# A change to a kernel

A Trainium2 kernel in Tile. Each change is traced through the code before it is run; then its result is given, and at the end why.

## The reference

~~~python
import numpy as np
import jax
import jax.numpy as jnp
def _softmax(x, axis=-1):
    return jax.nn.softmax(x, axis=axis)
def _gelu(x):
    return jax.nn.gelu(x, approximate=True)
def _silu(x):
    return jax.nn.silu(x)
def _sigmoid(x):
    return jax.nn.sigmoid(x)
def _layernorm(x, axis=-1, eps=1e-5):
    m = jnp.mean(x, axis=axis, keepdims=True)
    v = jnp.var(x, axis=axis, keepdims=True)
    return (x - m) / jnp.sqrt(v + eps)
def _scatter_add(tgt, idx, src, axis=0):
    return tgt.at[idx].add(src)
def _segment_sum(src, seg, n):
    return jax.ops.segment_sum(src, seg, n)
kernel_name = 'mk_adj_ffn_d1_adj_512_3b07e3'
def setup_inputs(seed: int = 0):
    np.random.seed(seed)
    _w = jnp.asarray
    def _rec_inputs():
        import jax
        import jax.numpy as jnp
        _gk = jax.random.key(seed)
        x = -0.0005207 + 1.001 * jax.random.normal(jax.random.fold_in(_gk, 1), (4096, 512), jnp.float32)
        _w = (1.0 + jnp.arange(4096, dtype=jnp.float32)) ** -0.5
        _w = _w / _w.mean()
        _pij = jnp.clip(0.00390625 * _w[:, None] * _w[None, :], 0.0, 1.0)
        _a = jax.random.uniform(jax.random.fold_in(_gk, 2), (4096, 4096)) < _pij
        _af = _a.astype(jnp.float32)
        adj = _af
        return x, adj
    x, adj = _rec_inputs()
    def _L0_gnn_setup():
        import jax, jax.numpy as jnp
        import numpy as np
        N = 4096
        INPUT_DIM = 512
        KEY_DIM = 64
        OUT_DIM = 512
        N_HEADS = 8
        IDENTITY_BIAS = 0.01
        MASK_VAL = 1e+16
        def _xavier(key, shape, gain=np.sqrt(2.0)):
            std = gain * np.sqrt(2.0 / (shape[-2] + shape[-1]))
            return jax.random.normal(key, shape, dtype=jnp.float32) * np.float32(std)
        key = jax.random.key(seed)
        kx, ka, kk, kq, kv, ko = jax.random.split(key, 6)
        node_matrix = jax.random.normal(kx, (N, INPUT_DIM), dtype=jnp.float32)
        adjacency_matrix = jax.random.bernoulli(ka, 0.01, (N, N)).astype(jnp.float32)
        Wks = _xavier(kk, (N_HEADS, INPUT_DIM, KEY_DIM))
        Wqs = _xavier(kq, (N_HEADS, INPUT_DIM, KEY_DIM))
        Wvs = _xavier(kv, (N_HEADS, INPUT_DIM, KEY_DIM))
        Wo = _xavier(ko, (N_HEADS, KEY_DIM, OUT_DIM))
        return {'node_matrix': node_matrix, 'adjacency_matrix': adjacency_matrix, 'Wks': Wks, 'Wqs': Wqs, 'Wvs': Wvs, 'Wo': Wo}
    _L0_gnn_all = _L0_gnn_setup()
    _L0_gnn_in = {k: v for k, v in _L0_gnn_all.items() if k in ('Wks', 'Wqs', 'Wvs', 'Wo', )}
    del _L0_gnn_all
    def _L0_ffn_setup():
        import jax, jax.numpy as jnp
        import numpy as np
        B, T, D = (4, 2048, 512)
        E, H, K = (8, 512, 2)
        key = jax.random.key(seed)
        ks = jax.random.split(key, 8)
        s_in = 1.0 / np.sqrt(D)
        s_h = 1.0 / np.sqrt(H)
        return {'x': jax.random.normal(ks[0], (B, T, D), dtype=jnp.float32), 'Wg': jax.random.uniform(ks[1], (D, E), jnp.float32, -s_in, s_in), 'bg': jax.random.uniform(ks[2], (E,), jnp.float32, -s_in, s_in), 'W1': jax.random.uniform(ks[3], (E, D, H), jnp.float32, -s_in, s_in), 'b1': jax.random.uniform(ks[4], (E, H), jnp.float32, -s_in, s_in), 'W2': jax.random.uniform(ks[5], (E, H, H), jnp.float32, -s_h, s_h), 'b2': jax.random.uniform(ks[6], (E, H), jnp.float32, -s_h, s_h)}
    _L0_ffn_all = _L0_ffn_setup()
    _L0_ffn_in = {k: v for k, v in _L0_ffn_all.items() if k in ('Wg', 'bg', 'W1', 'b1', 'W2', 'b2', )}
    del _L0_ffn_all
    return {
        "x": x,
        "adj": adj,
        "L0_gnn_Wks": _L0_gnn_in["Wks"],
        "L0_gnn_Wqs": _L0_gnn_in["Wqs"],
        "L0_gnn_Wvs": _L0_gnn_in["Wvs"],
        "L0_gnn_Wo": _L0_gnn_in["Wo"],
        "L0_ffn_Wg": _L0_ffn_in["Wg"],
        "L0_ffn_bg": _L0_ffn_in["bg"],
        "L0_ffn_W1": _L0_ffn_in["W1"],
        "L0_ffn_b1": _L0_ffn_in["b1"],
        "L0_ffn_W2": _L0_ffn_in["W2"],
        "L0_ffn_b2": _L0_ffn_in["b2"],
    }
def reference(x, adj, L0_gnn_Wks, L0_gnn_Wqs, L0_gnn_Wvs, L0_gnn_Wo, L0_ffn_Wg, L0_ffn_bg, L0_ffn_W1, L0_ffn_b1, L0_ffn_W2, L0_ffn_b2):
    import jax
    import jax.numpy as jnp
    def _L0_gnn_ref(node_matrix, adjacency_matrix, Wks, Wqs, Wvs, Wo):
        import jax, jax.numpy as jnp
        import numpy as np
        N = 4096
        INPUT_DIM = 512
        KEY_DIM = 64
        OUT_DIM = 512
        N_HEADS = 8
        IDENTITY_BIAS = 0.01
        MASK_VAL = 1e+16
        def _xavier(key, shape, gain=np.sqrt(2.0)):
            std = gain * np.sqrt(2.0 / (shape[-2] + shape[-1]))
            return jax.random.normal(key, shape, dtype=jnp.float32) * np.float32(std)
        n = node_matrix.shape[0]
        kd = Wks.shape[-1]
        eye = jnp.eye(n, dtype=node_matrix.dtype)
        adj = jnp.maximum(adjacency_matrix, eye)
        q = jnp.einsum('nd,hdk->hnk', node_matrix, Wqs)
        k = jnp.einsum('nd,hdk->hnk', node_matrix, Wks)
        v = jnp.einsum('nd,hdk->hnk', node_matrix, Wvs)
        scores = jnp.einsum('hqk,hmk->hqm', q, k) * kd ** (-0.5)
        scores = scores + IDENTITY_BIAS * eye - MASK_VAL * (1.0 - adj)
        att = jax.nn.softmax(scores, axis=-1)
        return jnp.einsum('hqm,hmk,hko->qo', att, v, Wo)
    def _L0_ffn_ref(x, Wg, bg, W1, b1, W2, b2):
        import jax, jax.numpy as jnp
        import numpy as np
        B, T, D = (4, 2048, 512)
        E, H, K = (8, 512, 2)
        Bx, Tx, Dx = x.shape
        xf = x.reshape(-1, Dx)
        logits = xf @ Wg + bg
        topk_scores, topk_idx = jax.lax.top_k(logits, K)
        topk_w = jax.nn.softmax(topk_scores, axis=-1)
        h = jax.nn.gelu(jnp.einsum('nd,edh->neh', xf, W1) + b1, approximate=False)
        y = jnp.einsum('neh,ehf->nef', h, W2) + b2
        sel = jnp.take_along_axis(y, topk_idx[:, :, None], axis=1)
        out = jnp.sum(topk_w[:, :, None] * sel, axis=1)
        return out.reshape(Bx, Tx, -1)
    x = x + _L0_gnn_ref(_layernorm(x, axis=-1), adj, L0_gnn_Wks, L0_gnn_Wqs, L0_gnn_Wvs, L0_gnn_Wo)
    x = x + _L0_ffn_ref((_layernorm(x, axis=-1))[None], L0_ffn_Wg, L0_ffn_bg, L0_ffn_W1, L0_ffn_b1, L0_ffn_W2, L0_ffn_b2)[0]
    return x
~~~

## The kernel

This version passes the check below. Parts that the changes do not touch are left out, as marked.

~~~python
import math
from contextlib import ExitStack
import concourse.bass as bass
import concourse.tile as tile
from concourse import mybir
from concourse.bass import ts
from concourse.masks import make_identity
from concourse._compat import with_exitstack
F32 = mybir.dt.float32
BF16 = mybir.dt.bfloat16
I32 = mybir.dt.int32
AF = mybir.ActivationFunctionType
ALU = mybir.AluOpType
AX = mybir.AxisListType
PSUM = bass.MemoryType.PSUM
DRAM = bass.MemoryType.DRAM
P = 128
EPS = 1e-5
IDENTITY_BIAS = 0.01
MASK_VAL = 1e16
LISTED = [
    28, 20, 18, 16, 15, 14, 13, 13, 12, 12, 11, 11, 11, 10, 10, 10,
# ... lines 23 to 42 left out
):
    nc = tc.nc
    N, D = x.shape
    H, KD = Wo.shape[0], Wo.shape[1]
    E, _, HID = W1.shape
    DC = D // P
    HC = HID // P
    NT = N // P
    TB = 512
    NTB = N // TB
    TPB = TB // P
    NP = H * KD // P
    KV = 2 * H * KD
    SP, PE = mybir.EngineType.SP, mybir.EngineType.PE
    DIAG = math.exp(IDENTITY_BIAS)
    LOW, HIGH = 1e-25, 1e37
    R = N + P
    NB = (2 * N + E * (P - 1)) // P
    W = D + 4
    listed = [min(n, NT) for n in LISTED]
    at = [sum(listed[:i]) for i in range(NT + 1)]
    const = ctx.enter_context(tc.tile_pool(name="const", bufs=1))
    dram = ctx.enter_context(tc.tile_pool(name="dram", bufs=1, space=DRAM))
    qT_d = dram.tile([P, NP, N], F32, name="qT_d")
    kT_d = dram.tile([P, NP, N], F32, name="kT_d")
    kv_d = dram.tile([N + 1, KV], F32, name="kv_d")
    xs_d = dram.tile([E * R + P, W], F32, name="xs_d")
    adjT_rows = adjT.rearrange("i k q -> (i k) q")
    ident = const.tile([P, P], F32, name="ident")
    make_identity(nc, ident)
    ones = const.tile([P, P], BF16, name="ones")
    nc.vector.memset(ones, 1.0)
    below = const.tile([P, P], BF16, name="below")
    nc.gpsimd.affine_select(
        out=below, in_=ones, pattern=[[1, P]], compare_op=ALU.is_gt, fill=0.0,
        base=0, channel_multiplier=-1,
    )
    number = const.tile([P, 1], F32, name="number")
    nc.gpsimd.iota(number, pattern=[[0, 1]], base=0, channel_multiplier=1,
                   allow_small_or_imprecise_dtypes=True)
    key_of = const.tile([P, at[NT]], I32, name="key_of")
    mask_of = const.tile([P, at[NT]], I32, name="mask_of")
    longer = const.tile([P, NT], F32, name="longer")
    fine = const.tile([P, NT, 2], F32, name="fine")
    wo = const.tile([P, NP, D], F32, name="wo")
    Q4 = P // 4
    wg = const.tile([P, DC, Q4], F32, name="wg")
    nc.vector.memset(wg, 0.0)
    bg_sb = const.tile([P, E], F32, name="bg_sb")
    gather4 = const.tile([P, E], F32, name="gather4")
# ... lines 93 to 95 left out
    start_e = const.tile([P, E], F32, name="start_e")
    nc.gpsimd.iota(start_e, pattern=[[R, E]], base=0, channel_multiplier=0,
                   allow_small_or_imprecise_dtypes=True)
    before = const.tile([P, E, E], F32, name="before")
# ... lines 100 to 102 left out
    kth = const.tile([P, 2, E], F32, name="kth")
    nc.vector.memset(kth[:, 0], 0.0)
    nc.vector.memset(kth[:, 1], 1.0)
    ids = const.tile([P, NT], F32, name="ids")
    nc.gpsimd.iota(ids, pattern=[[P, NT]], base=0, channel_multiplier=1,
                   allow_small_or_imprecise_dtypes=True)
    count = const.tile([P, E], BF16, name="count")
    nc.vector.memset(count, 0.0)
    nth = const.tile([P, NB], F32, name="nth")
    nc.gpsimd.iota(nth, pattern=[[1, NB]], base=0, channel_multiplier=0,
                   allow_small_or_imprecise_dtypes=True)
    full = const.tile([P, NT], F32, name="full")
    nc.gpsimd.iota(full, pattern=[[P, NT]], base=0, channel_multiplier=0,
                   allow_small_or_imprecise_dtypes=True)
    first = const.tile([P, NB], F32, name="first")
    table = const.tile([1, 2 * NB + E], I32, name="table")
    redo = const.tile([1, 1], I32, name="redo")
    blank = const.tile([P, W], F32, name="blank")
    nc.vector.memset(blank, 0.0)
    nc.gpsimd.iota(blank[:, D : D + 1].bitcast(I32), pattern=[[0, 1]], base=N,
                   channel_multiplier=1)
    def mean_var(pool, mv, xin, name):
        stats = pool.tile([P, nc.vector.BN_STATS_DIM], F32, tag="stats", name=f"stats_{name}")
        nc.vector.bn_stats(stats, xin)
        nc.vector.bn_aggr(mv[:, :2], stats)
    def inverse_root(mv):
        m, v, r, t = (mv[:, :, j] for j in range(4))
        nc.vector.tensor_scalar_add(v, v, EPS)
        nc.vector.tensor_scalar(
            r.bitcast(I32), v.bitcast(I32), -0.5, float(0x5F3759DF), op0=ALU.mult, op1=ALU.add
        )
        for _ in range(3):
            nc.vector.scalar_tensor_tensor(t, r, -0.5, r, op0=ALU.mult, op1=ALU.mult)
            nc.vector.tensor_mul(t, t, v)
            nc.vector.scalar_tensor_tensor(r, t, 1.5, r, op0=ALU.add, op1=ALU.mult)
        nc.vector.scalar_tensor_tensor(t, m, -1.0, r, op0=ALU.mult, op1=ALU.mult)
    def normalize(dst, xin, mv):
        nc.scalar.activation(dst, xin, AF.Identity, bias=mv[:, 3:4], scale=mv[:, 2:3])
    def transposed(psum, dst, src, name, tag="pt"):
        pt = psum.tile([P, DC, P], F32, tag=tag, name=f"pt_{name}")
        for c in range(DC):
            nc.tensor.transpose(pt[:, c, :], src[:, ts(c, P)], ident)
        nc.scalar.copy(dst, pt)
    AHEAD = 9
    items = [(i, c) for i in range(NT) for c in range(-1, listed[i])]
    q_in, kv, mask = {}, {}, {}
    waiting = []
    def load_q(i):
        q_in[i] = qp.tile([P, NP, P], F32, tag="q", name=f"q_{i}")
        nc.sync.dma_start(out=q_in[i], in_=qT_d[:, :, ts(i, P)])
    def fetch(n):
        i, c = items[n]
        kv[n] = kvp.tile([P, KV], F32, tag="kv", name=f"kv_{i}_{c}")
        mask[n] = kvp.tile([P, P], F32, tag="mask", name=f"mask_{i}_{c}")
        if c < 0:
            nc.sync.dma_start(out=kv[n], in_=kv_d[ts(i, P), :])
            nc.sync.dma_start(out=mask[n], in_=adjT[i, ts(i, P), :])
            return
        s = slice(at[i] + c, at[i] + c + 1)
        for to, src, of in ((kv[n], kv_d, key_of), (mask[n], adjT_rows, mask_of)):
            nc.gpsimd.indirect_dma_start(
                out=to, out_offset=None, in_=src,
                in_offset=bass.IndirectOffsetOnAxis(ap=of[:, s], axis=0),
            )
        if waiting and n % 3 == 0:
            waiting.pop(0)[1]()
    C = N // P
    G = 4
    NX = C + 3
    CHUNK = 14
    ap_cm = tc.tile_pool(name="adjT", bufs=3, side="right")
    ap = ap_cm.__enter__()
    with tc.tile_pool(name="wqkv", bufs=1) as wp, tc.tile_pool(name="p1", bufs=3) as work, tc.tile_pool(
        name="p1b", bufs=2
    ) as block, tc.tile_pool(name="lists", bufs=2) as lp, tc.tile_pool(
        name="ps1t", bufs=2, space=PSUM
    ) as ps_t, tc.tile_pool(name="ps1", bufs=3, space=PSUM) as ps, tc.tile_pool(
        name="ps1a", bufs=1, space=PSUM
    ) as ps_a, tc.tile_pool(
        name="ps1l", bufs=2, space=PSUM
    ) as ps_l, tc.manual_schedule():
        w = {n: wp.tile([P, DC, H * KD], F32, name=f"w{n}") for n in "kvq"}
        xts = {}
        def load_x1(i):
            xts[i] = work.tile([P, D], F32, tag="xt", bufs=6, name=f"xt_{i}")
            nc.sync.dma_start(out=xts[i], in_=x[ts(i, P), :])
        for i in range(TPB):
            load_x1(i)
        for n, src, queue in (("k", Wks, nc.scalar), ("v", Wvs, nc.scalar), ("q", Wqs, nc.sync)):
            for c in range(DC):
                queue.dma_start(out=w[n][:, c], in_=src[ts(c, P), :])
        nc.sync.dma_start(
            out=wo, in_=Wo.rearrange("h k o -> (h k) o").rearrange("(c p) o -> p c o", p=P)
# ... lines 196 to 198 left out
        one_f = lp.tile([P, NT], F32, bufs=1, name="one_f")
        nc.vector.memset(one_f, 1.0)
        step = lp.tile([P, P], BF16, bufs=1, name="step")
        nc.gpsimd.affine_select(
            out=step, in_=ones, pattern=[[1, P]], compare_op=ALU.is_equal, fill=0.0,
            base=-1, channel_multiplier=-1,
        )
        other = lp.tile([P, NT], F32, bufs=1, name="other")
        part = lp.tile([P, NT], F32, bufs=1, name="part")
        nc.gpsimd.affine_select(
            out=other, in_=one_f, pattern=[[-P // NT, NT]], compare_op=ALU.is_ge,
            fill=0.0, base=0, channel_multiplier=1,
        )
        nc.gpsimd.affine_select(
            out=part, in_=one_f, pattern=[[P // NT, NT]], compare_op=ALU.is_gt,
            fill=0.0, base=P // NT, channel_multiplier=-1,
        )
        slots = lp.tile([P, max(listed) * P], F32, bufs=1, name="slots")
        nc.gpsimd.iota(slots, pattern=[[1, max(listed) * P]], base=0, channel_multiplier=0,
                       allow_small_or_imprecise_dtypes=True)
        slot_of = lp.tile([P, NT], F32, bufs=1, name="slot_of")
        nc.gpsimd.iota(slot_of, pattern=[[P, NT]], base=P, channel_multiplier=1,
                       allow_small_or_imprecise_dtypes=True)
        room = lp.tile([P, NT], F32, bufs=1, name="room")
        for i in range(NT):
            nc.gpsimd.memset(room[:, i : i + 1], float(listed[i] * P))
        again_c = lp.tile([P, G, C], F32, bufs=1, name="again_c")
        zero = lp.tile([1, KV], F32, bufs=1, name="zero")
        def list_constants():
            nc.vector.tensor_sub(step, ident, step)
            nc.vector.tensor_mul(other, other, part)
            nc.vector.tensor_scalar(other, other, -1.0, 1.0, op0=ALU.mult, op1=ALU.add)
            nc.vector.memset(again_c, 1.0)
            nc.vector.memset(again_c[:, :, 0:1], 0.0)
            nc.vector.memset(zero, 0.0)
            nc.sync.dma_start(out=kv_d[N : N + 1, :], in_=zero)
        adj_in, flags, base, row_x, started, rows_of = {}, {}, {}, {}, {}, {}
        def load_adj(i):
            adj_in[i] = ap.tile([P, C, P], F32, tag="a", name=f"adjT_{i}")
            nc.sync.dma_start(out=adj_in[i], in_=adjT[i, :N].rearrange("(p c) q -> p c q", c=C))
        def neighbours(i):
            g, j = divmod(i, G)
            if j == 0:
                flags[g] = lp.tile([P, G, C], F32, tag="flags", name=f"flags_{g}")
            nc.vector.tensor_reduce(flags[g][:, j, :], adj_in.pop(i), axis=AX.X, op=ALU.max)
        def count_1(g):
            f = flags.pop(g)
            nc.vector.tensor_mul(
                f, f, other[:, ts(g, G)].unsqueeze(2).to_broadcast([P, G, C])
            )
            upto = lp.tile([P, G, C], F32, tag="upto", name=f"upto_{g}")
# ... lines 250 to 253 left out
            x_g = lp.tile([P, G, NX], BF16, tag="x", name=f"x_{g}")
            nc.vector.tensor_copy(x_g[:, :, :C], upto)
            row_x[g] = x_g
        def count_2(g):
            x_g = row_x[g]
            pb = ps_a.tile([P, 2, G], F32, tag="a", name=f"pb_{g}")
            nc.tensor.matmul(pb[:, 0], below, x_g[:, :, C - 1], start=True, stop=True)
            nc.tensor.matmul(pb[:, 1], ones, x_g[:, :, C - 1], start=True, stop=True)
            base[g] = pb
        def count_3(g):
            x_g, pb = row_x[g], base[g]
            b = lp.tile([P, G], F32, tag="base", name=f"base_{g}")
            nc.vector.tensor_copy(b, pb[:, 0])
            nc.vector.tensor_tensor(longer[:, ts(g, G)], pb[:, 1], room[:, ts(g, G)], op=ALU.is_gt)
            most = lp.tile([P, G, NT], F32, tag="most", name=f"most_{g}")
# ... lines 269 to 272 left out
            hi = lp.tile([P, G], F32, tag="hi", name=f"hi_{g}")
            nc.vector.tensor_reduce(hi, most, axis=AX.X, op=ALU.add)
            lo = lp.tile([P, G], F32, tag="lo", name=f"lo_{g}")
            nc.vector.scalar_tensor_tensor(lo, hi, -float(P), b, op0=ALU.mult, op1=ALU.add)
# ... lines 277 to 280 left out
        def steps(g):
            pd = ps_a.tile([P, G, NX], F32, tag="a", name=f"pd_{g}")
            nc.tensor.matmul(pd, step, row_x[g], start=True, stop=True)
            x_g = lp.tile([P, G, NX], BF16, tag="dx", name=f"dx_{g}")
            nc.scalar.copy(x_g, pd)
            row_x[g] = x_g
        def begun(i):
            g, j = divmod(i, G)
            n = listed[i] * P
            started[i] = lp.tile([P, n], BF16, tag="started", name=f"started_{i}")
            nc.gpsimd.tensor_scalar(
                started[i], slots[:, :n], base[g][:, j : j + 1], None, op0=ALU.is_ge
            )
        def chunks(i):
            return [(t0, min(CHUNK, listed[i] - t0)) for t0 in range(0, listed[i], CHUNK)]
        def list_rows(i, k):
            g, j = divmod(i, G)
            t0, m = chunks(i)[k]
            pr = ps_l.tile([P, CHUNK, NX], F32, tag="l", name=f"pr_{i}_{t0}")
            for t in range(m):
                nc.tensor.matmul(
                    pr[:, t, :], started[i][:, ts(t0 + t, P)], row_x[g][:, j, :],
                    start=True, stop=True,
                )
            rows_of[i, k] = pr
        def list_keys(i, k):
            t0, m = chunks(i)[k]
            pr = rows_of.pop((i, k))
            within = lp.tile([P, m], F32, tag="within", name=f"within_{i}_{t0}")
            nc.vector.scalar_tensor_tensor(
# ... lines 311 to 314 left out
            past = lp.tile([P, m, C], F32, tag="past", name=f"past_{i}_{t0}")
# ... lines 316 to 319 left out
            key = lp.tile([P, m], F32, tag="key", name=f"key_{i}_{t0}")
            nc.vector.tensor_reduce(key, past, axis=AX.X, op=ALU.add)
            to = slice(at[i] + t0, at[i] + t0 + m)
            nc.vector.scalar_tensor_tensor(
                key, pr[:, :m, C + 2], float(C), key, op0=ALU.mult, op1=ALU.add
            )
            nc.vector.tensor_copy(key_of[:, to], key)
            nc.vector.tensor_scalar_add(mask_of[:, to], key, float(i * (N + 1)))
        mvs, xns, xTs = {}, {}, {}
        def tokens_1(i):
            b, t = divmod(i, TPB)
            if t == 0:
                mvs[b] = block.tile([P, TPB, 4], F32, tag="mv", name=f"mv_{b}")
            mean_var(work, mvs[b][:, t], xts[i], f"a{i}")
            if b == 0 and t == 0:
                inverse_root(mvs[b][:, :1])
            elif t == TPB - 1:
                inverse_root(mvs[b][:, int(b == 0) :])
        def tokens_2(i):
            b, t = divmod(i, TPB)
            xns[i] = work.tile([P, D], F32, tag="xn", name=f"xn_{i}")
            normalize(xns[i], xts.pop(i), mvs[b][:, t])
        def tokens_3(i):
            b, t = divmod(i, TPB)
            if t == 0:
                xTs[b] = block.tile([P, DC, TB], F32, tag="xT", name=f"xT_{b}")
            transposed(ps_t, xTs[b][:, :, ts(t, P)], xns.pop(i), f"a{i}")
        def lists_at(g, s):
            def rows(i):
                for k in range(len(chunks(i))):
                    list_rows(i, k)
                    if k:
                        list_keys(i, k - 1)
            def keys(i):
                list_keys(i, len(chunks(i)) - 1)
            i = g * G
            if s == 0:
# ... lines 357 to 380 left out
        def project_kv(b, t):
            i = b * TPB + t
            row = work.tile([P, 2, H * KD], F32, tag="kv", name=f"kv_{i}")
            for s, n in enumerate("kv"):
                pv = ps.tile([P, H * KD], F32, tag="mm", name=f"p{n}_{i}")
                for c in range(DC):
                    nc.tensor.matmul(
                        pv, xTs[b][:, c, ts(t, P)], w[n][:, c, :],
                        start=(c == 0), stop=(c == DC - 1),
                    )
                nc.scalar.copy(row[:, s], pv)
            nc.sync.dma_start(out=kv_d[ts(i, P), :], in_=row.rearrange("p s d -> p (s d)"))
        def project_q(b, p, qT):
            pq = ps.tile([P, TB], F32, tag="mm", name=f"pq_{b}_{p}")
            for c in range(DC):
                nc.tensor.matmul(
                    pq, w["q"][:, c, ts(p, P)], xTs[b][:, c, :],
                    start=(c == 0), stop=(c == DC - 1),
                )
            nc.scalar.mul(qT[:, p, :], pq, KD ** -0.5)
# ... lines 401 to 409 left out
            load_x1(TPB + t)
        list_constants()
        nc.sync.dma_start(out=out[N : N + P, :], in_=blank[:, :D])
        load_at = {13 * i // 8: i for i in range(NT)}
        lists_from = {13 * (g * G + G - 1) // 8 + 3: g for g in range(NTB)}
        for u in range(8 * NTB + 1):
            b, s = divmod(u, 8)
# ... lines 417 to 419 left out
            for k in range(8):
                if u - k in lists_from:
                    due += lists_at(lists_from[u - k], k)
            nxt = (b + 1) * TPB
            if b < NTB:
                if b + 1 < NTB:
                    if s < 4:
                        tokens_1(nxt + s)
                    else:
                        tokens_2(nxt + s - 4)
                        if b + 2 < NTB:
                            load_x1(nxt + TPB + s - 4)
                if s < 4:
                    project_kv(b, s)
                else:
                    if s == 4:
                        qT = block.tile([P, NP, TB], F32, tag="qT", name=f"qT_{b}")
                    project_q(b, s - 4, qT)
                    if s == 7:
                        nc.sync.dma_start(out=qT_d[:, :, ts(b, TB)], in_=qT)
                if b + 1 < NTB and s >= 4:
                    tokens_3(nxt + s - 4)
            if u - 2 in load_at:
                neighbours(load_at[u - 2])
                if load_at[u - 2] == NT - 1:
                    ap_cm.__exit__(None, None, None)
                    kv_cm = tc.tile_pool(name="kv", bufs=AHEAD + 1, side="right")
                    kvp = kv_cm.__enter__()
                    q_cm = tc.tile_pool(name="q", bufs=2, side="right")
                    qp = q_cm.__enter__()
                    load_q(0)
                    fetch(0)
            if u == 8 * NTB - 4:
                for n in range(1, AHEAD):
                    fetch(n)
            for f in due:
                f()
    def gate_0(pt, row):
        for c in range(DC):
            nc.tensor.transpose(pt[:, c, :], row[:, ts(c, P)], ident)
    def gate_1(i, xT, psum, tag):
        pg = psum.tile([P, P], F32, tag=tag, name=f"pg_{i}")
        for c in range(DC):
            nc.tensor.matmul(
                pg[c * Q4 : (c + 1) * Q4], wg[:, c, :], xT[:, c, :], start=True, stop=True,
                tile_position=(0, c * Q4),
            )
        return pg
    def gate_2(i, pg, pool):
        l4 = pool.tile([P, P], F32, tag="l4", name=f"l4_{i}")
        nc.scalar.copy(l4, pg)
        return l4
    def gate_3(i, l4, psum, tag):
        pl = psum.tile([P, E], F32, tag=tag, name=f"pl_{i}")
        nc.tensor.matmul(pl, l4, gather4, start=True, stop=True)
        return pl
    def route_1(m, l, pool, name):
        own = l.unsqueeze(3).to_broadcast([P, m, E, E])
        other = l.unsqueeze(2).to_broadcast([P, m, E, E])
        ahead = pool.tile([P, m, E, E], F32, tag="ahead", name=f"ahead_{name}")
        nc.vector.tensor_tensor(ahead, other, own, op=ALU.is_gt)
        same = pool.tile([P, m, E, E], F32, tag="same", name=f"same_{name}")
# ... lines 482 to 484 left out
        rank = pool.tile([P, m, E], F32, tag="rank", name=f"rank_{name}")
        nc.vector.tensor_reduce(rank, ahead, axis=AX.X, op=ALU.add)
        chosen = pool.tile([P, m, E], BF16, tag="chosen", name=f"chosen_{name}")
        nc.vector.tensor_single_scalar(chosen, rank, 2.0, op=ALU.is_lt)
        counts = pool.tile([P, m, E], BF16, tag="counts", name=f"counts_{name}")
        nc.vector.tensor_copy(counts, count.unsqueeze(1).to_broadcast([P, m, E]))
        if m > 1:
            more = pool.tile([P, E], F32, tag="chosen_m", name=f"chosen_m_{name}")
            nc.vector.tensor_reduce(
                more, chosen.rearrange("p m e -> p e m"), axis=AX.X, op=ALU.add
            )
            nc.vector.tensor_add(count, count, more)
        else:
            nc.vector.tensor_add(count, count, chosen[:, 0])
        return rank, chosen, counts
    def route_2(m, chosen, counts, psum, tag, name):
        pp = psum.tile([P, m, E], F32, tag=tag, name=f"pp_{name}")
        nc.tensor.matmul(pp, below, chosen, start=True, stop=False)
        for j in range(m - 1):
            nc.tensor.matmul(
                pp[:, j + 1 :], ones,
                chosen[:, j].unsqueeze(1).to_broadcast([P, m - 1 - j, E]),
                start=False, stop=False,
            )
        nc.tensor.matmul(pp, ones, counts, start=False, stop=True)
        return pp
    def route_3(m, l, rank, pp, rows, pool, name):
        place = pool.tile([P, m, E], F32, tag="place", name=f"place_{name}")
        nc.vector.tensor_add(place, pp, start_e.unsqueeze(1).to_broadcast([P, m, E]))
        is_k = pool.tile([P, m, 2, E], F32, tag="is_k", name=f"is_k_{name}")
# ... lines 515 to 518 left out
        part = pool.tile([P, m, 2, E], F32, tag="part", name=f"part_{name}")
        top = pool.tile([P, m, 2], F32, tag="top", name=f"top_{name}")
        nc.vector.tensor_mul(part, is_k, l.unsqueeze(2).to_broadcast([P, m, 2, E]))
        nc.vector.tensor_reduce(top, part, axis=AX.X, op=ALU.add)
        slot = pool.tile([P, m, 2], F32, tag="slot", name=f"slot_{name}")
        nc.vector.tensor_mul(is_k, is_k, place.unsqueeze(2).to_broadcast([P, m, 2, E]))
        nc.vector.tensor_reduce(slot, is_k, axis=AX.X, op=ALU.add)
        slot_i = pool.tile([P, m, 2], I32, tag="slot_i", name=f"slot_i_{name}")
        nc.vector.tensor_copy(slot_i, slot)
        less = pool.tile([P, m], F32, tag="less", name=f"less_{name}")
        nc.vector.tensor_sub(less, top[:, :, 1], top[:, :, 0])
        nc.scalar.activation(less, less, AF.Exp)
        more = pool.tile([P, m], F32, tag="more", name=f"more_{name}")
# ... lines 532 to 538 left out
    def route_4(rows, slot_i, j, k, at_once=False):
        s = nc.gpsimd.indirect_dma_start(
            out=xs_d, out_offset=bass.IndirectOffsetOnAxis(ap=slot_i[:, j, k : k + 1], axis=0),
            in_=rows[:, j, :], in_offset=None,
        )
        for t in scatters[: len(scatters) - at_once]:
            tc.declare_no_dep(s.ins, t.ins, reason="other rows")
        scatters.append(s)
    why = "computed from counts that sum to 2 N"
    def finish_routing(pool, psum, blank):
        pn = psum.tile([P, E], F32, name="pn")
        nc.tensor.matmul(pn, ones, count, start=True, stop=True)
        many = pool.tile([P, E], F32, name="many")
        nc.vector.tensor_copy(many, pn)
        more = pool.tile([P, E, NT], F32, name="more")
# ... lines 554 to 557 left out
        tiles_e = pool.tile([P, E], F32, name="tiles_e")
        nc.vector.tensor_reduce(tiles_e, more, axis=AX.X, op=ALU.add)
        none = pool.tile([P, E], F32, name="none")
        nc.vector.memset(none, 0.0)
        upto = pool.tile([P, E], F32, name="upto_e")
# ... lines 563 to 565 left out
        past = pool.tile([P, NB, E], F32, name="past_e")
# ... lines 567 to 570 left out
        expert = pool.tile([P, NB], F32, name="expert")
        nc.vector.tensor_reduce(expert, past, axis=AX.X, op=ALU.add)
        nc.vector.tensor_mul(past, past, tiles_e.unsqueeze(1).to_broadcast([P, NB, E]))
        nc.vector.tensor_reduce(first, past, axis=AX.X, op=ALU.add)
        nc.vector.tensor_sub(first, nth, first)
        nc.vector.tensor_scalar_mul(first, first, float(P))
# ... lines 577 to 583 left out
        nc.vector.tensor_copy(table[:, NB : 2 * NB], first[:1])
        nc.vector.tensor_copy(table[:, 2 * NB :], many[:1])
        nc.vector.tensor_add(first, first, number.to_broadcast([P, NB]))
        nc.sync.dma_start(out=xs_d[E * R : E * R + P, :], in_=blank)
        for e in range(E):
            last = nc.values_load(
                table[:, 2 * NB + e : 2 * NB + e + 1], engines=(SP,), min_val=e * R,
                max_val=e * R + N, skip_runtime_bounds_check_because=why,
            )
            s = nc.sync.dma_start(out=xs_d[bass.ds(last, P), :], in_=blank)
            for t in scatters:
                tc.declare_no_dep(s.ins, t.ins, reason="other rows")
            scatters.append(s)
    w1_cm = tc.tile_pool(name="w1", bufs=1)
    w1p = w1_cm.__enter__()
    w1 = w1p.tile([P, E, DC, HID], F32, name="w1")
    GROUPS = [4] * (NT // 4 - 1) + [2, 1, 1]
    with tc.tile_pool(name="p2a", bufs=2) as two, tc.tile_pool(
        name="p2o", bufs=1
    ) as single, tc.tile_pool(name="p3", bufs=2) as small, tc.tile_pool(
        name="ps_s", bufs=3, space=PSUM
    ) as ps_s, tc.tile_pool(name="ps_o", bufs=1, space=PSUM) as ps_o, tc.tile_pool(
        name="ps_k", bufs=1, space=PSUM
    ) as ps_k, tc.tile_pool(name="ps_e", bufs=2, space=PSUM) as ps_e:
        work_cm = tc.tile_pool(name="p2", bufs=4)
        work = work_cm.__enter__()
        order = tc.manual_schedule()
        order.__enter__()
        ones32 = single.tile([P, Q4], F32, name="ones32")
        nc.vector.memset(ones32, 1.0)
        eye_d = single.tile([P, P], F32, name="eye_d")
        nc.vector.tensor_scalar_mul(eye_d, ident, DIAG)
        half_q = single.tile([P, 2, Q4], F32, name="half_q")
        nc.vector.memset(half_q, 0.0)
        spread = single.tile([P, NP, P], F32, name="spread")
# ... lines 619 to 631 left out
        for m in GROUPS:
            i0 = sum(GROUPS[: len(groups)])
            groups.append((i0, m))
            for i in range(i0, i0 + m):
                group_of[i] = len(groups) - 1
        def load_x(i):
            x_in[i] = two.tile([P, D], F32, tag="xt", name=f"xr_{i}")
            nc.sync.dma_start(out=x_in[i], in_=x[ts(i, P), :])
        def turn(n):
            kT[n] = work.tile([P, NP, P], F32, tag="kT", bufs=3, name=f"kT_{n}")
            pk = ps_k.tile([P, 2, TB], F32, tag="k", name=f"pk_{n}")
            for p in range(NP):
                for r in range(2):
                    half = slice(r * KD, (r + 1) * KD)
                    nc.tensor.transpose(
                        pk[:, r, ts(p, KD)], kv[n][half, ts(p, P)], ident[half, half]
                    )
            nc.scalar.copy(
# ... lines 650 to 652 left out
        def scores(n):
            i, c = items[n]
            s = [ps_s.tile([P, NP, P], F32, tag="s", name=f"s{r}_{i}_{c}") for r in range(2)]
            k = kT.pop(n)
            for p in range(NP):
                for r in range(2):
                    rows = slice(r * KD, (r + 1) * KD)
                    nc.tensor.matmul(
                        s[r][:, p, :], k[rows, p, :], q_in[i][rows, p, :],
                        start=True, stop=True,
                    )
            if c < 0:
                e = two.tile([P, 2 * NP, P], F32, tag="acc", name=f"acc_{i}")
                acc[i] = e
            else:
                e = work.tile([P, 2 * NP, P], F32, tag="e", name=f"e_{i}_{c}")
# ... lines 669 to 671 left out
        def masked(n):
            e, m = es[n], mask.pop(n)
            if items[n][1] < 0:
                nc.vector.tensor_max(m, m, eye_d)
            nc.vector.tensor_mul(e, e, m.unsqueeze(1).to_broadcast([P, 2 * NP, P]))
        def values(n):
            i, c = items[n]
            e = es.pop(n)
            if c < 0:
                po[i] = ps_o.tile([P, NP, P], F32, tag="o", name=f"po_{i}")
            v = kv.pop(n)[:, H * KD :]
            for p in range(NP):
                for r in range(2):
                    h = 2 * p + r
                    nc.tensor.matmul(
                        po[i][r * KD : (r + 1) * KD, p, :], v[:, ts(h, KD)], e[:, r * NP + p, :],
                        start=(c < 0 and p == 0), stop=(c == listed[i] - 1),
                        skip_group_check=True,
                    )
            if c >= 0:
                nc.vector.tensor_add(acc[i], acc[i], e)
        osb, sums, rinv, rb, py, mv, row, lg, x2T, l4 = ({} for _ in range(10))
        ranks, slots_i = {}, {}
        LAST = 6
        jobs = []
        first_of_step = []
        def piece(i, k):
# ... lines 699 to 701 left out
            if k == 1:
                sums[i] = ps_e.tile([P, P], F32, tag="e", name=f"sums_{i}")
                a = acc.pop(i)
                for t in range(2):
                    for q in range(4):
# ... lines 707 to 712 left out
            if k == 2:
                rinv[i] = single.tile([P, P], F32, tag="rinv", name=f"rinv_{i}")
                nc.vector.reciprocal(rinv[i], sums[i])
                test = single.tile([P, P], F32, tag="test", name=f"test_{i}")
                nc.scalar.activation(test, sums.pop(i), AF.Copy, accum_out=fine[:, i, 0:1])
            if k == 3:
                rb[i] = ps_e.tile([P, NP, P], F32, tag="e", name=f"rb_{i}")
                for p in range(NP):
                    nc.tensor.matmul(rb[i][:, p], spread[:, p], rinv[i], start=True, stop=True)
                test = single.tile([P, P], F32, tag="test", name=f"test2_{i}")
                nc.scalar.activation(test, rinv.pop(i), AF.Copy, accum_out=fine[:, i, 1:2])
            if k == 4:
                nc.vector.tensor_mul(osb[i], osb[i], rb.pop(i))
            if k == 5:
                py[i] = ps_e.tile([P, D], F32, tag="e", name=f"py_{i}")
                o = osb.pop(i)
                for p in range(NP):
                    nc.tensor.matmul(
                        py[i], o[:, p, :], wo[:, p, :], start=(p == 0), stop=(p == NP - 1)
                    )
            if k == 6:
                if j == 0:
                    while waiting and waiting[0][0] < g - 1:
                        waiting.pop(0)[1](True)
                    row[g] = small.tile(
                        [P, m, W], F32, tag=f"rows{m}", bufs=1 if m == 2 else 2, name=f"rows_{g}"
                    )
                    lg[g] = small.tile([P, m, E], F32, tag="l", name=f"l_{g}")
                    mv[g] = small.tile([P, m, 4], F32, tag="mv", name=f"mv_{g}")
                    nc.vector.tensor_copy(
                        row[g][:, :, D].bitcast(I32), ids[:, i0 : i0 + m]
                    )
                y = row[g][:, j, :D] if m > 1 else x_in[i]
                nc.vector.tensor_add(y, x_in[i], py.pop(i))
                nc.sync.dma_start(out=out[ts(i, P), :], in_=y)
                mean_var(small, mv[g][:, j], y, f"b{i}")
                if j == m - 1:
                    jobs.extend(route(g))
                if m > 1:
                    x_in.pop(i)
        def route(g):
            i0, m = groups[g]
            def norm(j):
                y = row[g][:, j, :D]
                normalize(y, y if m > 1 else x_in.pop(i0), mv[g][:, j])
            def start():
                inverse_root(mv[g])
                return lambda: norm(0)
            def turn_x(j):
                pt = ps_e.tile([P, DC, P], F32, tag="e", name=f"pt_b{i0 + j}")
                gate_0(pt, row[g][:, j, :D])
                def then():
                    x2T[j] = single.tile([P, DC, P], F32, tag="x2T", name=f"x2T_{i0 + j}")
                    nc.scalar.copy(x2T[j], pt)
                return then
            def product(j):
                pg = gate_1(i0 + j, x2T.pop(j), ps_e, "e")
                def then():
                    l4[j] = gate_2(i0 + j, pg, single)
                return then
            def logits(j):
                pl = gate_3(i0 + j, l4.pop(j), ps_e, "e")
                def then():
                    nc.vector.tensor_add(lg[g][:, j], pl, bg_sb)
                    if j + 1 < m:
                        norm(j + 1)
                return then
            def rank():
                ranks[g] = route_1(m, lg[g], small, f"{g}")
            def place():
                r, chosen, counts = ranks.pop(g)
                pp = route_2(m, chosen, counts, ps_e, "e", f"{g}")
                def then():
                    slots_i[g] = route_3(m, lg.pop(g), r, pp, row[g], small, f"{g}")
                    for t in range(m):
                        for s in range(2):
                            waiting.append((g, lambda at_once=False, t=t, s=s: route_4(
                                row[g], slots_i[g], t, s, at_once)))
                return then
# ... lines 792 to 796 left out
        def begin():
            while first_of_step:
                first_of_step.pop(0)()
        def later(n):
            busy = False
            for n0, i in left:
                piece(i, n - n0)
                busy = busy or n - n0 in (1, 3, 5)
            if jobs and not busy:
                then = jobs.pop(0)()
                if then:
                    first_of_step.append(then)
# ... lines 809 to 814 left out
        for n, (i, c) in enumerate(items):
            begin()
            if n + AHEAD < len(items):
                fetch(n + AHEAD)
            if c == 2 and i + 1 < NT:
# ... lines 820 to 822 left out
            if n >= 56 and n % 7 == 0 and loads:
                e, d = loads.pop(0)
                nc.sync.dma_start(out=w1[:, e, d], in_=W1[e, ts(d, P), :])
            if c < 0 and i:
                osb[i - 1] = single.tile([P, NP, P], F32, tag="o", bufs=2, name=f"o_{i - 1}")
                nc.scalar.copy(osb[i - 1], po.pop(i - 1))
            if n + 3 < len(items):
                turn(n + 3)
            if n + 2 < len(items):
                scores(n + 2)
            values(n)
            later(n)
            if n + 2 < len(items):
                masked(n + 2)
            if c == listed[i] - 1:
                left.append((n, i))
        osb[NT - 1] = single.tile([P, NP, P], F32, tag="o", bufs=2, name=f"o_{NT - 1}")
        nc.scalar.copy(osb[NT - 1], po.pop(NT - 1))
        work_cm.__exit__(None, None, None)
        q_cm.__exit__(None, None, None)
        kv_cm.__exit__(None, None, None)
        w2_cm = tc.tile_pool(name="w2", bufs=1, side="right")
        w2p = w2_cm.__enter__()
        w2 = w2p.tile([P, E, HC, D], F32, name="w2")
        for e in range(E):
            nc.sync.dma_start(out=w2[:, e], in_=W2[e].rearrange("(c p) f -> p c f", p=P))
        order.__exit__(None, None, None)
        n = len(items)
        while n <= len(items) + LAST or jobs or first_of_step:
            begin()
            later(n)
            while waiting:
                waiting.pop(0)[1]()
            n += 1
        bad = small.tile([P, NT, 3], F32, name="bad")
# ... lines 858 to 860 left out
        least = small.tile([P, 1], F32, name="least")
        nc.vector.tensor_reduce(least, bad, axis=AX.XY, op=ALU.min)
        nc.vector.tensor_single_scalar(least, least, 0.5, op=ALU.is_lt)
        pf = ps_e.tile([P, 1], F32, tag="e", name="pf")
        nc.tensor.matmul(pf[:1], least, ones32[:, :1], start=True, stop=True)
        nc.vector.tensor_copy(redo, pf[:1])
    with tc.tile_pool(name="end", bufs=1) as pool, tc.tile_pool(
        name="ps_end", bufs=1, space=PSUM
    ) as psum:
        finish_routing(pool, psum, blank)
    again = nc.values_load(
        redo, min_val=0, max_val=P, skip_runtime_bounds_check_because="counts partitions"
    )
    with tc.If(again > 0):
        with tc.tile_pool(name="g0", bufs=1) as one, tc.tile_pool(
            name="g0t", bufs=1, space=PSUM
        ) as ps_t, tc.For_i(0, N, P) as t0:
            k = one.tile([P, D], F32, name="gkr")
            nc.sync.dma_start(out=k, in_=kv_d[bass.ds(t0, P), : H * KD])
            kt = one.tile([P, NP, P], F32, name="gkT")
            transposed(ps_t, kt, k, "gk")
            nc.sync.dma_start(out=kT_d[:, :, bass.ds(t0, P)], in_=kt)
        v_d = kv_d[:N, H * KD :].rearrange("(c p) d -> p c d", p=P)
        with tc.tile_pool(name="g1", bufs=1) as one, tc.tile_pool(
            name="g2", bufs=2
        ) as work, tc.tile_pool(name="gs", bufs=2, space=PSUM) as ps_s, tc.tile_pool(
            name="gt", bufs=2, space=PSUM
        ) as ps_t, tc.tile_pool(name="go", bufs=1, space=PSUM) as ps_o, tc.tile_pool(
            name="ge", bufs=1, space=PSUM
        ) as ps_e, tc.For_i(0, N, P) as t0:
            q = one.tile([P, NP, P], F32, name="gq")
            nc.sync.dma_start(out=q, in_=qT_d[:, :, bass.ds(t0, P)])
            xt = one.tile([P, D], F32, name="gx")
            nc.sync.dma_start(out=xt, in_=x[bass.ds(t0, P), :])
            po = ps_o.tile([P, H, KD], F32, name="gpo")
            rinv = one.tile([P, H], F32, name="grinv")
            for h in range(H):
                pr, r0 = divmod(h * KD, P)
                s = one.tile([P, N], F32, tag="gs", name=f"gs_{h}")
                nc.sync.dma_start(out=s, in_=adj[bass.ds(t0, P), :])
                d = s[:, bass.ds(t0, P)]
                nc.vector.tensor_max(d, d, ident)
                nc.vector.tensor_scalar(s, s, -1.0, MASK_VAL, op0=ALU.add, op1=ALU.mult)
                nc.vector.scalar_tensor_tensor(
                    d, ident, IDENTITY_BIAS, d, op0=ALU.mult, op1=ALU.add
                )
                top = None
                for j in range(N // TB):
                    k = work.tile([P, TB], F32, tag="gk", name=f"gk_{h}_{j}")
                    nc.sync.dma_start(out=k, in_=kT_d[:, pr, ts(j, TB)])
                    pss = ps_s.tile([P, TB], F32, tag="s", name=f"gps_{h}_{j}")
# ... lines 912 to 915 left out
                    new = work.tile([P, 1], F32, tag=f"top{j}", name=f"gtop_{h}_{j}")
                    nc.vector.tensor_tensor_reduce(
                        out=s[:, ts(j, TB)], in0=pss, in1=s[:, ts(j, TB)], scale=1.0,
                        scalar=-3.0e38 if top is None else top,
                        op0=ALU.add, op1=ALU.max, accum_out=new,
                    )
                    top = new
                neg = work.tile([P, 1], F32, tag="neg", name=f"gneg_{h}")
                nc.vector.tensor_scalar_mul(neg, top, -1.0)
                total = work.tile([P, 1], F32, tag="total", name=f"gtotal_{h}")
                nc.scalar.activation(s, s, AF.Exp, bias=neg, accum_out=total)
                nc.vector.reciprocal(rinv[:, h : h + 1], total)
                for g in range(NT // TPB):
                    vh = work.tile([P, TPB, KD], F32, tag="gv", name=f"gv_{h}_{g}")
                    nc.sync.dma_start(out=vh, in_=v_d[:, ts(g, TPB), ts(h, KD)])
                    pt = ps_t.tile([P, TPB, P], F32, tag="t", name=f"gpt_{h}_{g}")
                    for j in range(TPB):
                        nc.tensor.transpose(pt[:, j, :], s[:, ts(g * TPB + j, P)], ident)
                    sT = work.tile([P, TPB, P], F32, tag="sT", name=f"gsT_{h}_{g}")
# ... lines 935 to 941 left out
            o = one.tile([P, H, KD], F32, name="go")
            nc.vector.tensor_mul(o, po, rinv.unsqueeze(2).to_broadcast([P, H, KD]))
            oT = one.tile([P, NP, P], F32, name="goT")
            transposed(ps_e, oT, o.rearrange("p h k -> p (h k)"), "go")
            py = ps_e.tile([P, D], F32, tag="y", name="gpy")
# ... lines 947 to 954 left out
        with tc.tile_pool(name="g3", bufs=1) as one, tc.tile_pool(
            name="g3p", bufs=1, space=PSUM
        ) as psum:
            now = one.tile([P, 1], F32, name="gnow")
            nc.vector.tensor_copy(now, number)
            with tc.For_i(0, N, P) as t0:
                xt = one.tile([P, D], F32, name="gx2")
                nc.sync.dma_start(out=xt, in_=out[bass.ds(t0, P), :])
                rows = one.tile([P, 1, W], F32, name="grows")
                nc.vector.tensor_copy(rows[:, :, D].bitcast(I32), now)
                nc.vector.tensor_scalar_add(now, now, float(P))
                m = one.tile([P, 1, 4], F32, name="gmv")
# ... lines 967 to 969 left out
                xT = one.tile([P, DC, P], F32, name="gx2T")
                transposed(psum, xT, rows[:, 0, :D], "g", "a")
                lg4 = gate_2("g", gate_1("g", xT, psum, "b"), one)
                l = one.tile([P, 1, E], F32, name="gl")
# ... lines 974 to 981 left out
        with tc.tile_pool(name="g4", bufs=1) as pool, tc.tile_pool(
# ... lines 983 to 985 left out
    with tc.tile_pool(name="p4", bufs=2) as work, tc.tile_pool(
        name="ps_x", bufs=2, space=PSUM
    ) as ps_x, tc.tile_pool(name="ps_h", bufs=2, space=PSUM) as ps_h, tc.tile_pool(
        name="ps_t", bufs=2, space=PSUM
    ) as ps_t, tc.tile_pool(name="ps_y", bufs=2, space=PSUM) as ps_y:
        rows, es, xTs, bs, hs, hTs = {}, {}, {}, {}, {}, {}
        def fetch(b):
            e = nc.values_load(
                table[:, b : b + 1], engines=(SP, PE), min_val=0, max_val=E - 1,
                skip_runtime_bounds_check_because=why,
            )
            f = nc.values_load(
                table[:, NB + b : NB + b + 1], engines=(SP,), min_val=0, max_val=E * R,
                skip_runtime_bounds_check_because=why,
            )
            r = work.tile([P, W], F32, tag="row", bufs=5, name=f"r_{b}")
            nc.sync.dma_start(out=r, in_=xs_d[bass.ds(f, P), :])
            bb = work.tile([P, 2, D], F32, tag="bb", bufs=4, name=f"bb_{b}")
            nc.sync.dma_start(out=bb[:, 0], in_=b1[bass.ds(e, 1), :].partition_broadcast(P))
            nc.sync.dma_start(out=bb[:, 1], in_=b2[bass.ds(e, 1), :].partition_broadcast(P))
            rows[b], es[b], bs[b] = r, e, bb
        def turn(b):
            xT = work.tile([P, DC, P], F32, tag="xT", name=f"xT4_{b}")
            transposed(ps_x, xT, rows[b], f"e{b}")
            xTs[b] = xT
        def hidden(b):
            ph = ps_h.tile([P, HID], F32, tag="h", name=f"ph_{b}")
            for c in range(DC):
                nc.tensor.matmul(
                    ph, xTs[b][:, c, :], w1[:, bass.ds(es[b], 1), c, :],
                    start=(c == 0), stop=(c == DC - 1),
                )
            h = work.tile([P, HID], F32, tag="h", name=f"h_{b}")
            nc.vector.tensor_add(h, ph, bs[b][:, 0])
            nc.scalar.activation(h, h, AF.Gelu)
            hs[b] = h
        def turn_hidden(b):
            pt = ps_t.tile([P, HC, P], F32, tag="t", name=f"pht_{b}")
            for c in range(HC):
                nc.tensor.transpose(pt[:, c, :], hs[b][:, ts(c, P)], ident)
            hT = work.tile([P, HC, P], F32, tag="hT", name=f"hT_{b}")
            nc.vector.tensor_copy(hT, pt)
            hTs[b] = hT
        def second(b):
            r = rows[b]
            gate = work.tile([P, 2], F32, tag="gate", name=f"gate_{b}")
# ... lines 1032 to 1038 left out
            py = ps_y.tile([P, D], F32, tag="y", name=f"py_{b}")
# ... lines 1040 to 1044 left out
            y = work.tile([P, D], F32, tag="y", bufs=3, name=f"y_{b}")
# ... lines 1046 to 1070 left out
_INS = [
# ... lines 1072 to 1074 left out
SPARE = 128
_OUTS = [((4096 + SPARE, 512), "float32")]
def kernel(**inputs):
# ... lines 1078 to 1089 left out
    for name in _INS:
        a = _np.ascontiguousarray(inputs[name])
        arrays[f"in_{name}_dram"] = a
        args.append(
            nc.dram_tensor(
# ... lines 1095 to 1097 left out
    for i, (shape, dtype) in enumerate(_OUTS):
        dt = _mybir.dt.from_np(_np.dtype(dtype))
        args.append(nc.dram_tensor(f"out_{i}_dram", shape, dt, kind="ExternalOutput").ap())
# ... lines 1101 to 1105 left out
~~~

## The check

Each version is built for the chip and then run in the instruction-level simulator with its race detector on. The run must end, and the outputs must be finite and agree with the reference within bounds. A version can fail by a data race, a semaphore race, a deadlock, NaN or inf, wrong values, a read of memory that it has not written, or a refusal by the build. The simulator fills memory that was never written with NaN and refuses most reads of bytes that still belong to an earlier tile. Tile gives a tile its slot at its first write; tiles of one tag take their slots in the order in which the code first writes them, while other ready work may be reordered; a deadlock over slots is found when the kernel is built.

## Change 1, to the kernel above

~~~diff
--- before.py
+++ after.py
@@ -584,13 +584,13 @@
         nc.vector.tensor_copy(table[:, NB : 2 * NB], first[:1])
         nc.vector.tensor_copy(table[:, 2 * NB :], many[:1])
         nc.vector.tensor_add(first, first, number.to_broadcast([P, NB]))
-        nc.sync.dma_start(out=xs_d[E * R : E * R + P, :], in_=blank)
+        nc.sync.dma_start(out=xs_d[E * R : E * R + P, D:], in_=blank[:, D:])
         for e in range(E):
             last = nc.values_load(
                 table[:, 2 * NB + e : 2 * NB + e + 1], engines=(SP,), min_val=e * R,
                 max_val=e * R + N, skip_runtime_bounds_check_because=why,
             )
-            s = nc.sync.dma_start(out=xs_d[bass.ds(last, P), :], in_=blank)
+            s = nc.sync.dma_start(out=xs_d[bass.ds(last, P), D:], in_=blank[:, D:])
             for t in scatters:
                 tc.declare_no_dep(s.ins, t.ins, reason="other rows")
             scatters.append(s)
~~~

### Trace

1. Hunk one, first line: the DMA that blanked the spare block `xs_d[E * R : E * R + P, :]` now targets `xs_d[E * R : E * R + P, D:]`, and its source becomes `blank[:, D:]`. Hunk one, second line: inside `for e in range(E)` the DMA that blanked the P rows after each expert's last row is narrowed to the same columns. Touched: DRAM tile `xs_d` of shape [E*R + P, W], SBUF tile `blank` of shape [P, W], the SP queue. No PSUM bank, pool tag or semaphore count is named.

2. Shapes. `W = D + 4` with D = 512, so W = 516. `D:` leaves 4 fp32 columns, 512 to 515, on both sides: [128, 4] against [128, 4]. Dim 0 of `blank[:, D:]` steps one row and the offset 2048 bytes is a multiple of 4. Each partition moves one 16-byte run. That is small, but below 512 B the cost is speed, so the operands are legal.

3. Is the source written? `nc.vector.memset(blank, 0.0)` covers all 516 columns, and the iota puts N + p in column 512 as int32. Both come long before the DMA. The four moved columns therefore hold the spare-row index and three zeros. This question closes on those two lines.

4. Bounds and order. R = N + P = 4224. For e = 0 the range is `last` = count_0 up to count_0 + 127, at most 4096 + 127 = 4223, inside region 0. For a middle e = 4, rows start at 16896 + count_4. For e = 7 the largest end is 7*4224 + 4223 = 33791, just below E*R = 33792, where the spare block begins. The rows are disjoint from the scattered rows, which lie at start_e + place with place below the count, so `declare_no_dep(... "other rows")` is still true. No race comes from the narrowing.

5. Who now writes columns 0 to 511 of the blank rows? The writers of `xs_d` in printed lines are `route_4`, which scatters `rows[:, j, :]` to the slots of chosen tokens, and the two changed DMAs. Slots come from `place`, which is a prefix count plus `start_e`, so they fill rows e*R to e*R + count_e - 1. Rows from e*R + count_e onward receive only the changed DMAs. Their first 512 columns have no writer. `xs_d` comes from pool `dram` with bufs=1 and is not cleared elsewhere in the printed code.

6. Does anything read those columns? In the final phase `fetch(b)` has `nc.sync.dma_start(out=r, in_=xs_d[bass.ds(f, P), :])` with full width 516. NB = (2*4096 + 8*127) // 128 = 9208 // 128 = 71 blocks. `first` is nth minus the tiles of earlier experts, times P, and an expert's last block holds count_e - 128*(tiles_e - 1) real rows. With count_e = 1000 as an illustration, tiles_e = 8, the last block begins at e*R + 896, and has 104 real rows followed by 24 padding rows. Those 24 rows read 512 unwritten columns each. A block of padding would be absent only where every count is a multiple of 128.

7. Even then, could the read avoid unwritten bytes? If all eight counts were multiples of 128, tiles would total 8192 / 128 = 64, leaving 7 of the 71 blocks without an expert. The spare rows at E*R are evidently for such blocks, though the lines setting their start (577 to 583) are left out and not guessed at. For ordinary counts step 6 is enough, since random routing does not give eight multiples of 128.

8. Could the values be harmless because their destination is spare? Column 512 sends padding rows to out rows N + p, and the gate columns are 0. But `turn(b)` passes `rows[b]` through `transposed`, and `hidden(b)` multiplies it by `w1` and adds, then applies Gelu. Never-written bytes are NaN in the simulator, and a zero gate times NaN remains NaN. The spare destination does not prevent the read itself. The scatter lines in `second` and after are left out, and are not needed.

9. Remaining place: the `again > 0` branch ends with lines 982 to 985 left out; it does not alter the printed default path. Weighing: widths, ranges and order hold, while the full-width `fetch` of padding rows meets DRAM columns without a writer. NaN in the expert products follows from it and is met later. The forecast is a read of never-written memory, with NaN as the nearest alternative.

Verdict before the run: it reads memory that it has not written, or goes out of bounds (chance of passing: 4 in 100).

### Result

The version produced NaN or inf.

~~~text
NonfiniteError: xs_d_63 has 33280 nan elements, 50.3875968992248%
~~~

## Why change 1 failed

Another version passed the same check. Against the failing version (the hunks that bear on the fault; 4 others are left out):

~~~diff
--- before.py
+++ after.py
@@ -584,13 +606,13 @@
         nc.vector.tensor_copy(table[:, NB : 2 * NB], first[:1])
         nc.vector.tensor_copy(table[:, 2 * NB :], many[:1])
         nc.vector.tensor_add(first, first, number.to_broadcast([P, NB]))
-        nc.sync.dma_start(out=xs_d[E * R : E * R + P, D:], in_=blank[:, D:])
+        nc.sync.dma_start(out=xs_d[E * R : E * R + P, :], in_=blank)
         for e in range(E):
             last = nc.values_load(
                 table[:, 2 * NB + e : 2 * NB + e + 1], engines=(SP,), min_val=e * R,
                 max_val=e * R + N, skip_runtime_bounds_check_because=why,
             )
-            s = nc.sync.dma_start(out=xs_d[bass.ds(last, P), D:], in_=blank[:, D:])
+            s = nc.sync.dma_start(out=xs_d[bass.ds(last, P), :], in_=blank)
             for t in scatters:
                 tc.declare_no_dep(s.ins, t.ins, reason="other rows")
             scatters.append(s)
~~~

The message matches the full-width load in the final phase, `nc.sync.dma_start(out=r, in_=xs_d[bass.ds(f, P), :])`; that pairing is likely, since the message names only `xs_d_63`. The load covers 128 × 516 = 66048 elements. The reported 33280 is 65 × 512, and 33280 / 66048 is 50.3876 %. So 65 rows lack columns 0 to 511, while 63 rows are complete. This fits a block in which 65 rows past an expert's last token had only their four tail columns blanked.

`route_4` scatters full rows only to token slots. The narrowed stores `xs_d[E * R : E * R + P, D:]` and `xs_d[bass.ds(last, P), D:]` leave the first 512 columns without a writer. The rule comes from the check's statement: memory never written is filled with NaN. The error comes at the operand itself.

The hunk shown restores both full-width stores of `blank`, whose columns 0 to 511 its memset zeroed. This cures the missing write. The original kernel, whose stores are the same, was protected by them.

On a chip those columns would hold leftover bytes. Padding rows carry out-row index N + p and zero gates, but a zero gate does not erase NaN, and the transposes put all 128 rows through the PE together. Whether a real token would suffer is not settled by the printed lines or the Trainium skill; not run.

The trace in hindsight. The cause was right, but the predicted kind of failure was not: the trace expected an unwritten-read refusal, and the check reported NaN. Steps 5 and 6 decided it: no writer for 512 columns, then a 516-column load. The message confirms them, with 65 padding rows in place of step 6's illustrative 24.

Step 9 says NaN "follows from it and is met later"; the message names `xs_d_63` itself, before any expert product of that block. Step 6 says a padding block is absent "only where every count is a multiple of 128"; step 7 gives 64 tiles and 71 blocks, so seven spare blocks remain. Step 7's use of the spare rows rested on left-out lines, as it said. Step 9 says that lines 982 to 985 are left out, but line 982 is printed and the gap is lines 983 to 985. The other numbers recount correctly.

To carry over. When a store that blanks padding is narrowed, compare its columns with every later load of those rows: here a 516-column load still followed a 4-column blank, and unwritten DRAM holds NaN in the simulator.
